# A change to a kernel

A Trainium2 kernel in Tile for eight cores. Each change is traced through the code before it is run; then its result is given, and at the end why.

## The inputs

From the reference program:

~~~python
kernel_name = 'mk_seq_preln_d1_jaxref_r8_0c5eb3'
~~~

The reference program's inputs, by name, type and shape, before any split over the cores:

~~~text
L0_attn_x: bfloat16 [32, 256, 128]
L0_attn_Wq: bfloat16 [128, 128]
L0_attn_Wk: bfloat16 [128, 128]
L0_attn_Wv: bfloat16 [128, 128]
L0_attn_Wo: bfloat16 [128, 128]
L0_ffn_gate_kernel: bfloat16 [128, 16]
L0_ffn_gate_bias: bfloat16 [16]
L0_ffn_w_gate: bfloat16 [16, 128, 64]
L0_ffn_w_up: bfloat16 [16, 128, 64]
L0_ffn_w_down: bfloat16 [16, 64, 128]
L0_ffn_sw_gate: bfloat16 [128, 128]
L0_ffn_sw_up: bfloat16 [128, 128]
L0_ffn_sw_down: bfloat16 [128, 128]
~~~

## The kernel

This version passes the check below.

~~~python
import ml_dtypes
import numpy as np
import concourse.bass as bass
import concourse.tile as tile
from concourse import mybir
from concourse.libnrt import PhysicalAddress, get_dma_mask_from_physical, logical_to_physical_core_id
from concourse.kernels.custom_comms.operand import DstId, remote_transfer
BF = mybir.dt.bfloat16
FH = mybir.dt.float16
F32 = mybir.dt.float32
ALU = mybir.AluOpType
ACTF = mybir.ActivationFunctionType
AX = mybir.AxisListType
DVE_HEADS = 5
ENG = mybir.EngineType
LIMIT = 16383.5
CORES = ("core_a", "core_b", "hbm")
def input_shard_spec():
    return {"L0_attn_x": (CORES, None, None)}
def _tables():
    ident = np.eye(128, dtype=np.float32)
    p = np.arange(128)[:, None] % 64
    up = (np.arange(128)[:, None] >= 64)
    i = np.arange(64)[None, :]
    own = (i >= p).astype(np.float32)
    nxt = (p > i).astype(np.float32)
    m0 = np.concatenate([np.where(up, nxt, own), np.where(up, own, nxt)], 1)
    m1 = np.concatenate([np.where(up, 0.0, own), np.where(up, own, nxt)], 1)
    heads = (((np.arange(128)[:, None] // 8) % 4) == np.arange(4)[None, :]).astype(np.float32)
    tie = np.broadcast_to(np.arange(16) * -1.2e-7, (128, 16)).astype(np.float32)
    j = np.arange(256)[None, :] - 128 - np.arange(128)[:, None]
    win = np.where((j <= 0) & (j > -64), 0.0, -1e30).astype(np.float32)
    return win, (np.concatenate([ident, m0, m1], 1).astype(ml_dtypes.bfloat16), ident.astype(np.float16),
            np.concatenate([heads, tie], 1).astype(np.float32))
def kernel(tc, ins, outs):
    nc = tc.nc
    out = outs[0]
    x = ins["L0_attn_x"]
    win, (tb_b, tb_h, tb_f) = _tables()
    table_b = nc.inline_tensor(tb_b, "table_b")
    table_h = nc.inline_tensor(tb_h, "table_h")
    table_f = nc.inline_tensor(tb_f, "table_f")
    table_s = nc.inline_tensor(win, "table_s")
    comb_dram = nc.dram_tensor("comb_dram", [2, 16, 512], BF)
    from contextlib import ExitStack
    with ExitStack() as es:
        const = es.enter_context(tc.sbuf_pool(name="const", bufs=1))
        work = es.enter_context(tc.sbuf_pool(name="work", bufs=2))
        big = es.enter_context(tc.psum_pool(name="big", bufs=2))
        acc = es.enter_context(tc.psum_pool(name="acc", bufs=1))
        tr = acc
        nc.scalar.preload_act_table_set("natural_log_exp_and_others")
        xs = const.tile([128, 8, 128], BF, name="xs")
        xv = x[:, :, :].rearrange("b (p k) c -> p b k c", k=2)
        xb = xs[:].rearrange("p (b k) c -> p b k c", k=2)
        wn = const.tile([128, 4, 128], BF, name="wn")
        cb_t = const.tile([128, 384], BF, name="cb_t")
        idh = const.tile([128, 128], FH, name="idh")
        cf = const.tile([128, 20], F32, name="cf")
        W = {nm: ins["L0_attn_W" + nm][:, :] for nm in "qkvo"}
        nc.sync.dma_start(out=xb[:, 0], in_=xv[:, 0])
        nc.scalar.dma_start(out=cb_t[:], in_=table_b[:, :])
        nc.gpsimd.dma_start(out=idh[:], in_=table_h[:, :])
        nc.sync.dma_start(out=wn[:, 0, :], in_=W["q"])
        nc.scalar.dma_start(out=wn[:, 1, :], in_=W["k"])
        nc.gpsimd.dma_start(out=xb[:, 2], in_=xv[:, 2])
        nc.sync.dma_start(out=xb[:, 1], in_=xv[:, 1])
        nc.scalar.dma_start(out=wn[:, 2, :], in_=W["v"])
        nc.gpsimd.dma_start(out=xb[:, 3], in_=xv[:, 3])
        nc.sync.dma_start(out=cf[:], in_=table_f[:, :])
        nc.sync.dma_start(out=wn[:, 3, :], in_=W["o"])
        gk = const.tile([128, 16], BF, name="gk")
        nc.sync.dma_start(out=gk[:], in_=ins["L0_ffn_gate_kernel"][:, :])
        gb = const.tile([128, 16], BF, name="gb")
        nc.sync.dma_start(out=gb[:], in_=ins["L0_ffn_gate_bias"][:].partition_broadcast(128))
        wg = const.tile([128, 9, 128], BF, name="wg")
        wu = const.tile([128, 9, 128], BF, name="wu")
        wd = const.tile([128, 9, 128], BF, name="wd")
        for w, a, bnm in ((wg, "w_gate", "sw_gate"), (wu, "w_up", "sw_up")):
            nc.sync.dma_start(out=w[:, 0:8, :].rearrange("p a (e m) -> p (a e) m", e=2),
                              in_=ins["L0_ffn_" + a][:, :, :].rearrange("e h m -> h e m"))
            nc.sync.dma_start(out=w[:, 8, :], in_=ins["L0_ffn_" + bnm][:, :])
        nc.sync.dma_start(out=wd[:, 0:8, :], in_=ins["L0_ffn_w_down"][:, :, :].flatten_outer_dims().rearrange("(a p) h -> p a h", p=128))
        nc.sync.dma_start(out=wd[:, 8, :], in_=ins["L0_ffn_sw_down"][:, :])
        idb = cb_t[:, 0:128]
        msk = cb_t[:, 128:384].rearrange("p (k f) -> p k f", k=2)
        vz = const.tile([128, 4, 2, 16, 9], FH, name="vz")
        vf = const.tile([128, 8, 16, 9], FH, name="vf")
        ones = const.tile([128, 1], BF, name="ones")
        smask = const.tile([128, 256], F32, name="smask")
        zero = const.tile([128, 512], BF, name="zero")
        bias = const.tile([128, 16], F32, name="bias")
        kc = const.tile([128, 4], F32, name="kc")
        nc.vector.memset(kc[:, 0:2], 1e-5)
        nc.vector.memset(kc[:, 2:4], -0.5)
        nc.vector.memset(vf[:, :, :, 8], 1.0)
        nc.vector.memset(zero[:], 0.0)
        nc.gpsimd.memset(ones[:], 1.0)
        nc.gpsimd.memset(vz[0:64, :, 1], 0.0)
        nc.gpsimd.memset(vz[64:128, :, 0], 0.0)
        xn = const.tile([128, 8, 128], FH, name="xn")
        xnT = const.tile([128, 1024], FH, name="xnT")
        kT = const.tile([128, 1024], FH, name="kT")
        qT = const.tile([128, 1024], FH, name="qT")
        qm = const.tile([128, 4, 1024], FH, name="qm")
        wt = const.tile([128, 4, 128], BF, name="wt")
        x1 = const.tile([128, 8, 128], F32, name="x1")
        xn2T = const.tile([128, 8, 128], FH, name="xn2T")
        lg = const.tile([128, 8, 16], F32, name="lg")
        rls = const.tile([128, 4, 2, 16], F32, name="rls")
        mine = const.tile([128, 8, 128], BF, name="mine")
        every = [const.tile([128, 8, 512], BF, name="every%d" % k) for k in range(2)]
        scale = float(1.0 / np.sqrt(8.0))
        st_, mv_, rs_ = {}, {}, {}
        def ln_stats(key, src):
            st = work.tile([128, 2, 6], F32, name="st", bufs=3)
            mv = work.tile([128, 2, 2], F32, name="mv", bufs=3)
            for k in range(2):
                nc.vector.bn_stats(out=st[:, k, :], in_=src[:, k, :])
                nc.vector.bn_aggr(out=mv[:, k, :], in_=st[:, k, :])
            mv_[key] = mv
        def ln_rstd(key, pool=False):
            rs = work.tile([128, 2], F32, name="rs", bufs=3)
            mv = mv_[key]
            if pool:
                nc.gpsimd.tensor_tensor(out=rs[:], in0=mv[:, :, 1], in1=kc[:, 0:2], op=ALU.add)
                nc.gpsimd.tensor_tensor(out=rs[:], in0=rs[:], in1=kc[:, 2:4], op=ALU.pow)
            else:
                nc.scalar.activation(out=rs[:], in_=mv[:, :, 1], func=ACTF.Ln, bias=kc[:, 0:1])
                nc.scalar.activation(out=rs[:], in_=rs[:], func=ACTF.Exp, scale=-0.5)
            rs_[key] = rs
        def ln_apply(key, src, dst, eng):
            for k in range(2):
                eng.tensor_scalar(out=dst[:, k, :], in0=src[:, k, :], scalar1=mv_[key][:, k, 0:1], scalar2=rs_[key][:, k:k + 1],
                                  op0=ALU.subtract, op1=ALU.mult)
        def xsb(b):
            return xs[:, 2 * b:2 * b + 2, :]
        def warm(n, dst):
            for _ in range(n):
                nc.tensor.matmul(dst, lhsT=zero[:, 0:128], rhs=zero[:, 0:dst.free_size()], start=False, stop=False, skip_group_check=True)
        hold = {"slow": False}
        def p_stats(b):
            ln_stats(("a", b), xsb(b))
        def p_rstd(b):
            ln_rstd(("a", b))
        def p_apply(b):
            ln_apply(("a", b), xsb(b), xn[:, 2 * b:2 * b + 2, :], nc.vector)
        def p_tr(b):
            xp = tr.tile([128, 2, 128], FH, name="xp", tag="pre")
            for k in range(2):
                nc.tensor.transpose(xp[:, k, :], xn[:, 2 * b + k, :], idh[:])
            hold["xp", b] = xp
        def p_xnT(b):
            sl = slice(256 * b, 256 * b + 256)
            nc.vector.tensor_copy(out=xnT[:, sl].rearrange("c (p k) -> c p k", k=2), in_=hold["xp", b][:].rearrange("c k p -> c p k"))
        def p_qk(b):
            sl = slice(256 * b, 256 * b + 256)
            qk = acc.tile([128, 2, 256], F32, name="qk", tag="pre")
            for k in range(2):
                nc.tensor.matmul(qk[:, k, :], lhsT=wt[:, k, :], rhs=xnT[:, sl], start=True, stop=True)
            hold["qk", b] = qk
        def p_v(b):
            vp = tr.tile([128, 2, 16, 8], F32, name="vp", tag="ffn" if b < 2 else "pre")
            for k in range(2):
                t = 2 * b + k
                nc.tensor.matmul(vp[:, k].rearrange("p h d -> p (h d)"), lhsT=xnT[:, 128 * t:128 * t + 128], rhs=wt[:, 2, :], start=True, stop=True)
            hold["vp", b] = vp
        def p_qT(b):
            nc.scalar.copy(out=qT[:, 256 * b:256 * b + 256], in_=hold["qk", b][:, 0, :])
        def p_kT(b, eng):
            eng(out=kT[:, 256 * b:256 * b + 256], in_=hold["qk", b][:, 1, :])
        def p_vf(b):
            nc.scalar.copy(out=vf[:, 2 * b:2 * b + 2, :, 0:8].rearrange("p t h d -> p (t h) d"), in_=hold["vp", b][:].rearrange("p t h d -> p (t h) d"))
            nc.gpsimd.tensor_copy(out=vz[0:64, b, 0], in_=vf[0:64, 2 * b])
            nc.gpsimd.tensor_copy(out=vz[64:128, b, 1], in_=vf[64:128, 2 * b])
        def p_qm(b):
            sl = slice(256 * b, 256 * b + 256)
            for j in range(4):
                nc.vector.tensor_scalar(out=qm[:, j, sl], in0=qT[:, sl], scalar1=cf[:, j:j + 1], scalar2=None, op0=ALU.mult)
        o_, pt_, s_ = {}, {}, {}
        def score(u):
            t, rr = u // 2, u % 2
            hf = t % 2
            s = big.tile([128, 2, 4, 128], F32, name="s", tag="big")
            s_[u] = s
            with tc.high_priority():
                for r2 in range(2):
                    r = 2 * rr + r2
                    rows = slice(32 * r, 32 * r + 32)
                    nc.tensor.matmul(s[0:64, r2, :, :], lhsT=kT[rows, 128 * t:128 * t + 64],
                                     rhs=qm[rows, :, 128 * t:128 * t + 128], start=True, stop=True, tile_position=(32 * r, 0))
                    lo = 128 * t + (128 if hf == 0 else 64)
                    base = qm[rows, :, lo:lo + 64]
                    rhs = bass.AP(base.tensor, base.offset, [base.ap[0], base.ap[1], [-64 if hf == 0 else 0, 2], base.ap[2]])
                    nc.tensor.matmul(s[64:128, r2, :, :].rearrange("p j (k i) -> p j k i", k=2), lhsT=kT[rows, 128 * t + 64:128 * t + 128],
                                     rhs=rhs, start=True, stop=True, tile_position=(32 * r, 64))
        def expo(u):
            pt = work.tile([128, 8, 128], BF, name="pt", bufs=4)
            pt_[u] = pt
            e = nc.scalar.activation(out=pt[:], in_=s_[u][:].rearrange("p r j c -> p (r j) c"), func=ACTF.Exp, scale=scale)
            if u >= 14:
                hold.setdefault("exps", []).append(e)
        def mask(u):
            pt = pt_[u]
            mk = msk[:, (u // 2) % 2, :].unsqueeze(1)
            for eng, a, n in ((nc.vector, 0, DVE_HEADS), (nc.gpsimd, DVE_HEADS, 8 - DVE_HEADS)):
                if n:
                    eng.tensor_tensor(out=pt[:, a:a + n, :], in0=pt[:, a:a + n, :], in1=mk.to_broadcast([128, n, 128]), op=ALU.mult)
        def values(u):
            t, rr = u // 2, u % 2
            b, hf = t // 2, t % 2
            if u % 4 == 0:
                o = acc.tile([128, 2, 16, 9], F32, name="o", tag="pre" if b == 3 else "o")
                o_[b] = o
                nc.tensor.matmul(o[:].rearrange("p t h d -> p (t h d)"), lhsT=zero[:, 0:128], rhs=zero[:, 0:288], start=True, stop=False, skip_group_check=True)
            o, pt = o_[b], pt_[u]
            for k in range(8):
                h = 8 * rr + k
                if hf == 0:
                    nc.tensor.matmul(o[0:64, :, h, :], lhsT=pt[:, k, 0:64], rhs=vz[:, b, :, h, :], start=False, stop=False, skip_group_check=True)
                    nc.tensor.matmul(o[64:128, 0, h, :], lhsT=pt[:, k, 64:128], rhs=vf[:, t, h, :], start=False, stop=True, skip_group_check=True)
                else:
                    nc.tensor.matmul(o[:, 1, h, :], lhsT=pt[:, k, :], rhs=vf[:, t, h, :], start=False, stop=True, skip_group_check=True)
        def f_norm(b):
            o = o_[b]
            rl = rls[:, b]
            nc.vector.reciprocal(out=rl, in_=o[:, :, :, 8])
            on = work.tile([128, 2, 16, 8], FH, name="on")
            nc.vector.tensor_tensor(out=on[:].rearrange("p t h d -> p (t h) d"), in0=o[:, :, :, 0:8].rearrange("p t h d -> p (t h) d"),
                                    in1=rl.rearrange("p t h -> p (t h)").unsqueeze(2).to_broadcast([128, 32, 8]), op=ALU.mult)
            hold["on", b] = on
        def f_otr(b):
            on = hold["on", b]
            op = tr.tile([128, 2, 128], FH, name="op", tag="wo")
            for k in range(2):
                nc.tensor.transpose(op[:, k, :], on[:, k].rearrange("p h d -> p (h d)"), idh[:])
            hold["op", b] = op
        def f_oT(b):
            oT = work.tile([128, 2, 128], FH, name="oT")
            nc.scalar.copy(out=oT[:], in_=hold["op", b][:])
            hold["oT", b] = oT
        def f_wo(b):
            ap = tr.tile([128, 2, 128], F32, name="ap", tag="wo")
            od = hold["oT", b][:].rearrange("c t p -> c (t p)").rearrange("c (p k) -> c k p", k=2)
            for k in range(2):
                nc.tensor.matmul(ap[:, k, :], lhsT=od[:, k, :], rhs=wt[:, 3, :], start=True, stop=True)
            hold["ap", b] = ap
        def f_x1(b):
            xb1 = x1[:, 2 * b:2 * b + 2, :]
            nc.vector.tensor_tensor(out=xb1, in0=hold["ap", b][:], in1=xsb(b), op=ALU.add)
            ln_stats(("f", b), xb1)
        def f_rstd(b):
            ln_rstd(("f", b), pool=(b >= 2 and not hold["slow"]))
        def f_apply(b):
            xn2 = work.tile([128, 2, 128], FH, name="xn2")
            ln_apply(("f", b), x1[:, 2 * b:2 * b + 2, :], xn2, nc.vector)
            hold["xn2", b] = xn2
        def f_tr(b):
            xp2 = tr.tile([128, 2, 128], FH, name="xp2", tag="ffn")
            for k in range(2):
                nc.tensor.transpose(xp2[:, k, :], hold["xn2", b][:, k, :], idh[:])
            hold["xp2", b] = xp2
        def f_xT(b):
            nc.vector.tensor_copy(out=xn2T[:, 2 * b:2 * b + 2, :], in_=hold["xp2", b][:])
        def f_lg(b):
            lp = tr.tile([128, 2, 16], F32, name="lp", tag="ffn")
            for k in range(2):
                nc.tensor.matmul(lp[:, k, :], lhsT=xn2T[:, 2 * b + k, :], rhs=gk[:], start=True, stop=True)
            hold["lp", b] = lp
        def f_sig(b):
            lb = lg[:, 2 * b:2 * b + 2, :]
            if b >= 2 or hold["slow"]:
                nc.scalar.activation(out=lb, in_=hold["lp", b][:], func=ACTF.Tanh, scale=0.5)
            else:
                e = nc.scalar.activation(out=lb, in_=hold["lp", b][:], func=ACTF.Exp, scale=-1.0)
                hold.setdefault("exps", []).append(e)
        def f_sg2(b):
            lb = lg[:, 2 * b:2 * b + 2, :]
            if b >= 2 or hold["slow"]:
                nc.vector.tensor_scalar(out=lb, in0=lb, scalar1=0.5, scalar2=0.5, op0=ALU.mult, op1=ALU.add)
            else:
                nc.vector.tensor_scalar(out=lb, in0=lb, scalar1=1.0, scalar2=None, op0=ALU.add)
                nc.vector.reciprocal(out=lb, in_=lb)
        cbs = [const.tile([128, 8, 512], BF, name="cb%d" % k) for k in range(2)]
        def router(hb):
            T = 4
            e = lg[:, 4 * hb:4 * hb + 4, :]
            sc = work.tile([128, T, 16], F32, name="sc")
            nc.vector.tensor_tensor(out=sc[:], in0=e, in1=bias[:].unsqueeze(1).to_broadcast([128, T, 16]), op=ALU.add)
            yield
            s2 = sc[:].rearrange("p t (g k) -> p (t g) k", k=2)
            hi = work.tile([128, T * 8], F32, name="hi")
            ps = work.tile([128, T * 8], F32, name="ps")
            nc.vector.tensor_tensor(out=hi[:], in0=s2[:, :, 0], in1=s2[:, :, 1], op=ALU.max)
            yield
            nc.vector.tensor_tensor(out=ps[:], in0=s2[:, :, 0], in1=s2[:, :, 1], op=ALU.add)
            yield
            h2 = hi[:].rearrange("p (g k) -> p g k", k=2)
            p2 = ps[:].rearrange("p (g k) -> p g k", k=2)
            gs = work.tile([128, T * 4], F32, name="gs")
            nc.vector.tensor_tensor(out=gs[:], in0=h2[:, :, 0], in1=h2[:, :, 1], op=ALU.add)
            yield
            nc.vector.tensor_tensor(out=gs[:], in0=gs[:], in1=p2[:, :, 0], op=ALU.max)
            yield
            nc.vector.tensor_tensor(out=gs[:], in0=gs[:], in1=p2[:, :, 1], op=ALU.max)
            yield
            g2 = gs[:].rearrange("p (g k) -> p g k", k=2)
            gh = work.tile([128, T * 2], F32, name="gh")
            gl = work.tile([128, T * 2], F32, name="gl")
            nc.vector.tensor_tensor(out=gh[:], in0=g2[:, :, 0], in1=g2[:, :, 1], op=ALU.max)
            yield
            nc.vector.tensor_tensor(out=gl[:], in0=g2[:, :, 0], in1=g2[:, :, 1], op=ALU.min)
            yield
            gh2 = gh[:].rearrange("p (g k) -> p g k", k=2)
            gl2 = gl[:].rearrange("p (g k) -> p g k", k=2)
            ta = work.tile([128, T], F32, name="ta")
            tb = work.tile([128, T], F32, name="tb")
            nc.vector.tensor_tensor(out=ta[:], in0=gh2[:, :, 0], in1=gh2[:, :, 1], op=ALU.min)
            yield
            nc.vector.tensor_tensor(out=tb[:], in0=gl2[:, :, 0], in1=gl2[:, :, 1], op=ALU.max)
            yield
            nc.vector.tensor_tensor(out=ta[:], in0=ta[:], in1=tb[:], op=ALU.max)
            yield
            gm = work.tile([128, T, 4], F32, name="gm")
            nc.vector.tensor_tensor(out=gm[:], in0=gs[:].rearrange("p (t g) -> p t g", g=4),
                                    in1=ta[:].unsqueeze(2).to_broadcast([128, T, 4]), op=ALU.is_ge)
            yield
            mk = work.tile([128, T, 16], F32, name="mk")
            nc.vector.tensor_tensor(out=mk[:].rearrange("p t (g k) -> p (t g) k", k=4), in0=sc[:].rearrange("p t (g k) -> p (t g) k", k=4),
                                    in1=gm[:].rearrange("p t g -> p (t g)").unsqueeze(2).to_broadcast([128, T * 4, 4]), op=ALU.mult)
            yield
            t8 = work.tile([128, T, 8], F32, name="t8")
            for t in range(T):
                nc.vector.max(out=t8[:, t, :], in_=mk[:, t, :])
            yield
            sm = work.tile([128, T], F32, name="sm")
            nc.vector.tensor_reduce(out=sm[:], in_=t8[:, :, 0:4], axis=AX.X, op=ALU.add)
            yield
            nc.vector.tensor_scalar(out=sm[:], in0=sm[:], scalar1=1e-20, scalar2=None, op0=ALU.add)
            yield
            nc.vector.reciprocal(out=sm[:], in_=sm[:])
            yield
            ge = work.tile([128, T, 16], F32, name="ge")
            nc.vector.tensor_tensor(out=ge[:], in0=mk[:], in1=t8[:, :, 3:4].to_broadcast([128, T, 16]), op=ALU.is_ge)
            yield
            nc.vector.scalar_tensor_tensor(out=ge[:], in0=ge[:], scalar=2.5, in1=mk[:], op0=ALU.mult, op1=ALU.mult)
            yield
            cw = work.tile([128, 16, T], BF, name="cw")
            nc.vector.tensor_tensor(out=cw[:].rearrange("p e t -> p t e"), in0=ge[:], in1=sm[:].unsqueeze(2).to_broadcast([128, T, 16]), op=ALU.mult)
            yield
            cp = acc.tile([64, 128], BF, name="cp", tag="ffn")
            nc.tensor.transpose(cp[:], cw[:].rearrange("p e t -> p (e t)"), idb)
            cT = work.tile([64, 128], BF, name="cT")
            nc.vector.tensor_copy(out=cT[:], in_=cp[:])
            yield
            queue = nc.scalar if hold["slow"] else nc.sync
            queue.dma_start(out=comb_dram[hb].rearrange("e (t p) -> (e t) p", p=128), in_=cT[:])
            cb = cbs[hb]
            v = comb_dram[hb].rearrange("(a e) n -> e a n", e=2)
            for a0 in (0, 4):
                for sd in range(2):
                    queue.dma_start(out=cb[64 * sd:64 * sd + 64, a0:a0 + 4, :], in_=v[sd, a0:a0 + 4].unsqueeze(0).to_broadcast([64, 4, 512]))
        gu_, hh_, y_ = {}, {}, {}
        def gate_up(hb, a):
            rhs = xn2T[:, 4 * hb:4 * hb + 4, :].rearrange("p t c -> p (t c)")
            if "gus" in hold:
                gu_[hb, a] = hold["gus"][moe.index((hb, a)) % 2]
            else:
                gu_[hb, a] = big.tile([128, 2, 512], F32, name="gu", tag="big")
            gu = gu_[hb, a]
            nc.tensor.matmul(gu[:, 0, :], lhsT=wg[:, a, :], rhs=rhs, start=True, stop=True)
            nc.tensor.matmul(gu[:, 1, :], lhsT=wu[:, a, :], rhs=rhs, start=True, stop=True)
        def hidden(hb, a):
            gu = gu_[hb, a]
            sg = work.tile([128, 512], BF, name="sg", bufs=6)
            act = nc.scalar.activation(out=sg[:], in_=gu[:, 0, :], func=ACTF.Silu)
            for other in () if hold["slow"] else hold["exps"]:
                tc.add_manual_dep(act.ins, other.ins.name, mybir.DependencyInfo(mybir.DependencyClass.NoSync, mybir.DependencyReason.DATA))
            if not hold["slow"] or hb == 0:
                hh_[hb, a] = work.tile([128, 512], BF, name="hh", bufs=20)
            hh = hh_[hb, a]
            if hb == 0 or a not in (4, 7):
                ub = work.tile([128, 512], BF, name="ub", bufs=6)
                nc.scalar.copy(out=ub[:], in_=gu[:, 1, :])
                eng = nc.gpsimd if a in ((3, 0, 2, 5, 4), (8, 3, 2))[hb] and not hold["slow"] else nc.vector
                eng.tensor_tensor(out=hh[:], in0=ub[:], in1=sg[:], op=ALU.mult)
            else:
                nc.vector.tensor_tensor(out=hh[:], in0=gu[:, 1, :], in1=sg[:], op=ALU.mult)
        def combine(hb, a):
            hh = hh_[hb, a]
            if a < 8:
                nc.vector.tensor_tensor(out=hh[:], in0=hh[:], in1=cbs[hb][:, a, :], op=ALU.mult)
        def down(hb, a, first, last):
            if first:
                y = acc.tile([128, 4, 128], F32, name="y", tag=("o", "pre")[hb])
                y_[hb] = y
                nc.tensor.matmul(y[:].rearrange("p t c -> p (t c)"), lhsT=zero[:, 0:128], rhs=zero[:], start=True, stop=False, skip_group_check=True)
            y, hh = y_[hb], hh_[hb, a]
            for t in range(4):
                nc.tensor.matmul(y[:, t, :], lhsT=hh[:, 128 * t:128 * t + 128], rhs=wd[:, a, :], start=False, stop=last, skip_group_check=True)
            if last:
                nc.vector.tensor_tensor(out=mine[:, 4 * hb:4 * hb + 4, :], in0=y[:], in1=x1[:, 4 * hb:4 * hb + 4, :], op=ALU.add)
        cc = es.enter_context(tc.collective(replica_groups=[list(range(8))], shared_outs=[every[0][:], every[1][:]], sems=14))
        ov = out[:, :, :].rearrange("(r h b) (p k) c -> h p r b (k c)", r=8, h=2, k=2)
        def send(hb):
            src = mine[:, 4 * hb:4 * hb + 4, :]
            flat = src.rearrange("p t c -> p (t c)")
            for arm in tc.SwitchCoreId([ENG.Pool, ENG.SP]):
                rank = arm.logical % 8
                root = logical_to_physical_core_id(arm.logical - rank, arm.node_id_4, trn_type="TRN2")
                if rank:
                    pa = PhysicalAddress.from_phys(root)
                    cc.remote_dma_fused([remote_transfer(dst_ids=[DstId(rid=pa.rid, pnc=pa.pnc)],
                                                         dma_engine_mask=get_dma_mask_from_physical(arm.pa.phys, root),
                                                         remote_sem=cc.sems[7 * hb + rank - 1].sem, src=flat, dst=every[hb][:, rank, :])])
                else:
                    cc.wait_entry_barrier(synchronizes=[])
                    nc.sync.dma_start(out=ov[hb, :, 0], in_=src.rearrange("p (b k) c -> p b (k c)", k=2))
                    for r in range(1, 8):
                        peer = logical_to_physical_core_id(arm.logical + r, arm.node_id_4, trn_type="TRN2")
                        got = every[hb][:, r, :]
                        cc.wait_inc(cc.sems[7 * hb + r - 1], bin(get_dma_mask_from_physical(peer, arm.pa.phys)).count("1"), acquire=[got])
                        nc.sync.dma_start(out=ov[hb, :, r], in_=got.rearrange("p (b f) -> p b f", b=2))
        def slow_attention(b, sbufs):
            o = acc.tile([128, 2, 16, 9], F32, name="o", tag="o")
            o_[b] = o
            nc.tensor.matmul(o[:].rearrange("p t h d -> p (t h d)"), lhsT=zero[:, 0:128], rhs=zero[:, 0:288], start=True, stop=False, skip_group_check=True)
            for hf in range(2):
                t = 2 * b + hf
                for r in range(4):
                    rows = slice(32 * r, 32 * r + 32)
                    kts = range(1 - hf, 2)
                    k0 = 128 * kts[0]
                    s = sbufs[r % 2][:].rearrange("p a (j k) -> p (a j) k", k=256)
                    for j in range(4):
                        nc.tensor.matmul(s[:, j, k0:256], lhsT=qm[rows, j, 128 * t:128 * t + 128],
                                         rhs=kT[rows, 128 * t - 128 + k0:128 * t + 128], start=True, stop=True, tile_position=(32 * r, 0))
                    sm = work.tile([128, 4, 256], F32, name="slow_s")
                    mx = work.tile([128, 4], F32, name="slow_m")
                    pq = work.tile([128, 4, 256], FH, name="slow_p")
                    n = 256 - k0
                    nc.vector.tensor_scalar(out=sm[:, :, k0:256], in0=s[:, :, k0:256], scalar1=scale, scalar2=None, op0=ALU.mult)
                    nc.vector.tensor_tensor(out=sm[:, :, k0:256], in0=sm[:, :, k0:256], in1=smask[:, k0:256].unsqueeze(1).to_broadcast([128, 4, n]), op=ALU.add)
                    nc.vector.tensor_reduce(out=mx[:], in_=sm[:, :, k0:256], axis=AX.X, op=ALU.max)
                    nc.vector.tensor_tensor(out=sm[:, :, k0:256], in0=sm[:, :, k0:256], in1=mx[:].unsqueeze(2).to_broadcast([128, 4, n]), op=ALU.subtract)
                    nc.scalar.activation(out=pq[:, :, k0:256], in_=sm[:, :, k0:256], func=ACTF.Exp)
                    pp = acc.tile([128, 2, 4, 128], FH, name="slow_pp", tag="wo")
                    pT = work.tile([128, 2, 4, 128], FH, name="slow_pT")
                    for kt in kts:
                        for j in range(4):
                            nc.tensor.transpose(pp[:, kt, j, :], pq[:, j, 128 * kt:128 * kt + 128], idh[:])
                    nc.vector.tensor_copy(out=pT[:, kts[0]:2], in_=pp[:, kts[0]:2])
                    for kt in kts:
                        for j in range(4):
                            nc.tensor.matmul(o[:, hf, 4 * r + j, :], lhsT=pT[:, kt, j, :], rhs=vf[:, t - 1 + kt, 4 * r + j, :],
                                             start=False, stop=kt == 1, skip_group_check=True)
        def slow_path(done):
            hold["slow"] = True
            nc.scalar.dma_start(out=smask[:], in_=table_s[:, :])
            bufs = hold["gus"]
            for b in range(4):
                slow_attention(b, bufs)
                for f in (f_norm, f_otr, f_oT, f_wo, f_x1, f_rstd, f_apply, f_tr, f_xT, f_lg, f_sig, f_sg2):
                    f(b)
            for hb in range(2):
                for _ in router(hb):
                    pass
            for i, (hb, a) in enumerate(moe[:done]):
                gate_up(hb, a)
                hidden(hb, a)
                if hb == 0:
                    combine(hb, a)
                    down(hb, a, a == order[0], a == order[-1])
            for k in range(done, min(done + 2, len(moe))):
                gate_up(*moe[k])
            hold["slow"] = False
        with tc.manual_schedule(engines={ENG.PE, ENG.SP}):
            idle = acc.tile([128, 512], F32, name="idle", tag="o")
            nc.tensor.matmul(idle[:], lhsT=zero[:, 0:128], rhs=zero[:], start=True, stop=True, skip_group_check=True)
            warm(4, idle[:])
            wtp = tr.tile([128, 4, 128], BF, name="wtp", tag="wo")
            for k in range(3):
                nc.tensor.transpose(wtp[:, k, :], wn[:, k, :], idb)
            warm(1, idle[:])
            p_stats(0)
            p_rstd(0)
            nc.scalar.copy(out=wt[:, 0:3, :], in_=wtp[:, 0:3, :])
            p_apply(0)
            p_tr(0)
            warm(3, idle[:])
            p_xnT(0)
            p_qk(0)
            p_v(0)
            warm(4, idle[:])
            p_qT(0)
            p_kT(0, nc.vector.tensor_copy)
            p_qm(0)
            score(0)
            score(1)
            expo(0)
            p_stats(1)
            p_rstd(1)
            p_apply(1)
            p_tr(1)
            warm(1, idle[:])
            p_xnT(1)
            p_qk(1)
            p_vf(0)
            p_qT(1)
            p_kT(1, nc.scalar.copy)
            mask(0)
            p_qm(1)
            p_v(1)
            expo(1)
            nc.tensor.transpose(wtp[:, 3, :], wn[:, 3, :], idb)
            p_vf(1)
            nc.scalar.copy(out=wt[:, 3, :], in_=wtp[:, 3, :])
            warm(2, idle[:])
            mask(1)
            nc.gpsimd.tensor_add(out=bias[:], in0=cf[:, 4:20], in1=gb[:])
        with tc.manual_schedule(engines={ENG.SP}):
            act, dve, pe = {}, {}, {}
            def at(d, step, f, *a):
                d.setdefault(step, []).append((f, a))
            for b in (2, 3):
                z = 4 * (b - 2)
                at(dve, z, p_stats, b)
                at(act, z + 1, p_rstd, b)
                at(dve, z + 2, p_apply, b)
                at(pe, z + 2, p_tr, b)
                at(dve, z + 3, p_xnT, b)
                at(pe, z + 3, p_qk, b)
                at(pe, z + 3, p_v, b)
                at(act, z + 4, p_qT, b)
                at(act, z + 4, p_kT, b, nc.scalar.copy)
                at(act, z + 4, p_vf, b)
                at(dve, z + 5, p_qm, b)
            for b in range(4):
                z = 4 * b
                for d, k, f in ((dve, 5, f_norm), (pe, 5, f_otr), (act, 6, f_oT), (pe, 6, f_wo), (dve, 7, f_x1), (act, 8, f_rstd),
                                (dve, 8, f_apply), (pe, 8, f_tr), (dve, 9, f_xT), (pe, 9, f_lg), (act, 10, f_sig), (dve, 10, f_sg2)):
                    at(d, z + k, f, b)
            def run(d, step):
                for f, a in d.get(step, []):
                    if a[0] == 3 and step > 12:
                        with tc.high_priority():
                            f(*a)
                    else:
                        f(*a)
            order = (8, 1, 3, 0, 2, 5, 4, 6, 7)
            moe = [(hb, a) for hb in range(2) for a in order]
            LAG = 7
            gi = [0]
            chains = []
            def drain(n):
                for _ in range(n):
                    if chains:
                        try:
                            next(chains[0])
                        except StopIteration:
                            chains.pop(0)
            def gate_next():
                if gi[0] < len(moe):
                    gate_up(*moe[gi[0]])
                    gi[0] += 1
            for u in range(16):
                if u > 1:
                    expo(u)
                if u + 2 < 16:
                    score(u + 2)
                run(act, u)
                run(dve, u)
                if u >= 14:
                    gate_next()
                if u > 1:
                    mask(u)
                if u > 0:
                    values(u - 1)
                run(pe, u)
            with tc.block(schedule_with_timeline_sim=True):
                values(15)
                for u in range(16, 25):
                    run(act, u)
                    run(dve, u)
                    run(pe, u)
                    if u == 16:
                        for _ in router(0):
                            pass
                with tc.high_priority():
                    for _ in router(1):
                        pass
                rf = rls[:].rearrange("p b t h -> p (b t h)")
                okt = work.tile([128, 128], F32, name="okt")
                cnt = work.tile([128, 1], F32, name="cnt")
                nc.vector.tensor_scalar(out=okt[:], in0=rf, scalar1=1e-25, scalar2=None, op0=ALU.is_ge)
                nc.vector.scalar_tensor_tensor(out=okt[:], in0=rf, scalar=1e25, in1=okt[:], op0=ALU.is_le, op1=ALU.mult)
                nc.vector.tensor_reduce(out=cnt[:], in_=okt[:], axis=AX.X, op=ALU.add)
                cnb = work.tile([128, 1], BF, name="cnb")
                nc.vector.tensor_copy(out=cnb[:], in_=cnt[:])
                fl = acc.tile([1, 1], F32, name="fl", tag="ffn")
                nc.tensor.matmul(fl[:], lhsT=cnb[:], rhs=ones[:], start=True, stop=True)
                fi = const.tile([1, 1], mybir.dt.int32, name="fi")
                nc.vector.tensor_scalar(out=fi[:], in0=fl[:], scalar1=LIMIT, scalar2=None, op0=ALU.is_ge)
                def moe_step(i):
                    if i < len(moe):
                        hidden(*moe[i])
                        gate_next()
                    if i >= LAG:
                        hb, a = moe[i - LAG]
                        combine(hb, a)
                        down(hb, a, a == order[0], a == order[-1])
                def rest(i0):
                    send(0)
                    for i in range(i0, len(moe) + LAG):
                        moe_step(i)
                    send(1)
                split = 9 + LAG
                for i in range(split):
                    moe_step(i)
                    if i == 8:
                        flag = nc.values_load(fi[0:1, 0:1], min_val=0, max_val=1)
            g0 = gi[0]
            hold["gus"] = sorted((gu_[moe[k]] for k in (split, split + 1)), key=lambda g: g is not gu_[moe[split + split % 2]])
            with tc.If(flag > 0) as cond:
                rest(split)
            gi[0] = g0
            with cond.Else():
                slow_path(split)
                rest(split)
~~~

## The check

Each version is built for the chip and then run in the instruction-level simulator with its race detector on. The run must end, and the outputs must be finite and agree with the reference within bounds. A version can fail by a data race, a semaphore race, a deadlock, NaN or inf, wrong values, a read of memory that it has not written, or a refusal by the build. The simulator fills memory that was never written with NaN and refuses most reads of bytes that still belong to an earlier tile. Tile gives a tile its slot at its first write; tiles of one tag take their slots in the order in which the code first writes them, while other ready work may be reordered; a deadlock over slots is found when the kernel is built. The race detector takes semaphore waits and drains, with what follows from them, as order. Queue order serves between TensorE's matmuls and transposes, except in the row-tile case below; on another engine it does not order a compute instruction's write after an earlier compute instruction's read, whatever the distance. It also counts as data races, when nothing orders them, two engines on one PSUM bank and 32-partition quadrant, reads included; two matmuls from different row tiles of one tiling mode into one bank and quadrant; and two Pool instructions in which different Q7 cores both read or both write the same 16 partitions, the cores being counted from each operand's start partition. A wait on an engine's compute instruction covers its earlier compute instructions. Most reads of SBUF or PSUM bytes last written under another tensor's name are refused, padding included.

## Change 1, to the kernel above

~~~diff
--- before.py
+++ after.py
@@ -41,7 +41,9 @@
     table_h = nc.inline_tensor(tb_h, "table_h")
     table_f = nc.inline_tensor(tb_f, "table_f")
     table_s = nc.inline_tensor(win, "table_s")
-    comb_dram = nc.dram_tensor("comb_dram", [2, 16, 512], BF)
+    pk = (np.arange(128)[:, None, None, None] == (16 * np.arange(8)[:, None] + 8 * (np.arange(128)[None, :] >= 64))[None, None] + np.arange(4)[:, None, None])
+    table_p = nc.inline_tensor(pk.astype(ml_dtypes.bfloat16), "table_p")
+    comb_dram = nc.dram_tensor("comb_dram", [128, 128], BF)
     from contextlib import ExitStack
     with ExitStack() as es:
         const = es.enter_context(tc.sbuf_pool(name="const", bufs=1))
@@ -82,6 +84,8 @@
             nc.sync.dma_start(out=w[:, 8, :], in_=ins["L0_ffn_" + bnm][:, :])
         nc.sync.dma_start(out=wd[:, 0:8, :], in_=ins["L0_ffn_w_down"][:, :, :].flatten_outer_dims().rearrange("(a p) h -> p a h", p=128))
         nc.sync.dma_start(out=wd[:, 8, :], in_=ins["L0_ffn_sw_down"][:, :])
+        pick = const.tile([128, 4, 8, 128], BF, name="pick")
+        nc.sync.dma_start(out=pick[:], in_=table_p[:, :, :, :])
         idb = cb_t[:, 0:128]
         msk = cb_t[:, 128:384].rearrange("p (k f) -> p k f", k=2)
         vz = const.tile([128, 4, 2, 16, 9], FH, name="vz")
@@ -281,10 +285,17 @@
             else:
                 nc.vector.tensor_scalar(out=lb, in0=lb, scalar1=1.0, scalar2=None, op0=ALU.add)
                 nc.vector.reciprocal(out=lb, in_=lb)
-        cbs = [const.tile([128, 8, 512], BF, name="cb%d" % k) for k in range(2)]
-        def router(hb):
-            T = 4
-            e = lg[:, 4 * hb:4 * hb + 4, :]
+        cbs = {1: const.tile([128, 8, 512], BF, name="cb1")}
+        cT = const.tile([128, 128], BF, name="cT")
+        cp_ = {}
+        def spread(a):
+            cbp = acc.tile([128, 4, 128], F32, name="cbp", tag=("wo", "pre")[order.index(a) % 2])
+            cp_[a] = cbp
+            for t in range(4):
+                nc.tensor.matmul(cbp[:, t, :], lhsT=pick[:, t, a, :], rhs=cT[:], start=True, stop=True)
+        def router():
+            T = 8
+            e = lg[:]
             sc = work.tile([128, T, 16], F32, name="sc")
             nc.vector.tensor_tensor(out=sc[:], in0=e, in1=bias[:].unsqueeze(1).to_broadcast([128, T, 16]), op=ALU.add)
             yield
@@ -348,18 +359,16 @@
             cw = work.tile([128, 16, T], BF, name="cw")
             nc.vector.tensor_tensor(out=cw[:].rearrange("p e t -> p t e"), in0=ge[:], in1=sm[:].unsqueeze(2).to_broadcast([128, T, 16]), op=ALU.mult)
             yield
-            cp = acc.tile([64, 128], BF, name="cp", tag="ffn")
+            cp = acc.tile([128, 128], BF, name="cp", tag="ffn")
             nc.tensor.transpose(cp[:], cw[:].rearrange("p e t -> p (e t)"), idb)
-            cT = work.tile([64, 128], BF, name="cT")
             nc.vector.tensor_copy(out=cT[:], in_=cp[:])
             yield
             queue = nc.scalar if hold["slow"] else nc.sync
-            queue.dma_start(out=comb_dram[hb].rearrange("e (t p) -> (e t) p", p=128), in_=cT[:])
-            cb = cbs[hb]
-            v = comb_dram[hb].rearrange("(a e) n -> e a n", e=2)
-            for a0 in (0, 4):
+            queue.dma_start(out=comb_dram[:, :], in_=cT[:])
+            v = comb_dram[:, :].rearrange("(a e h t) p -> h e a (t p)", e=2, h=2, t=4)
+            for hb, a0 in ((1, 0), (1, 4)):
                 for sd in range(2):
-                    queue.dma_start(out=cb[64 * sd:64 * sd + 64, a0:a0 + 4, :], in_=v[sd, a0:a0 + 4].unsqueeze(0).to_broadcast([64, 4, 512]))
+                    queue.dma_start(out=cbs[hb][64 * sd:64 * sd + 64, a0:a0 + 4, :], in_=v[hb, sd, a0:a0 + 4].unsqueeze(0).to_broadcast([64, 4, 512]))
         gu_, hh_, y_ = {}, {}, {}
         def gate_up(hb, a):
             rhs = xn2T[:, 4 * hb:4 * hb + 4, :].rearrange("p t c -> p (t c)")
@@ -389,7 +398,12 @@
         def combine(hb, a):
             hh = hh_[hb, a]
             if a < 8:
-                nc.vector.tensor_tensor(out=hh[:], in0=hh[:], in1=cbs[hb][:, a, :], op=ALU.mult)
+                if hb == 0:
+                    nc.vector.tensor_tensor(out=hh[:], in0=cp_[a][:].rearrange("p t c -> p (t c)"), in1=hh[:], op=ALU.mult)
+                    if order.index(a) + 2 < 9 and a != 8:
+                        spread(order[order.index(a) + 2])
+                else:
+                    nc.vector.tensor_tensor(out=hh[:], in0=hh[:], in1=cbs[hb][:, a, :], op=ALU.mult)
         def down(hb, a, first, last):
             if first:
                 y = acc.tile([128, 4, 128], F32, name="y", tag=("o", "pre")[hb])
@@ -462,9 +476,10 @@
                 slow_attention(b, bufs)
                 for f in (f_norm, f_otr, f_oT, f_wo, f_x1, f_rstd, f_apply, f_tr, f_xT, f_lg, f_sig, f_sg2):
                     f(b)
-            for hb in range(2):
-                for _ in router(hb):
-                    pass
+            for _ in router():
+                pass
+            spread(order[1])
+            spread(order[2])
             for i, (hb, a) in enumerate(moe[:done]):
                 gate_up(hb, a)
                 hidden(hb, a)
@@ -549,7 +564,7 @@
                         f(*a)
             order = (8, 1, 3, 0, 2, 5, 4, 6, 7)
             moe = [(hb, a) for hb in range(2) for a in order]
-            LAG = 7
+            LAG = 9
             gi = [0]
             chains = []
             def drain(n):
@@ -563,32 +578,31 @@
                 if gi[0] < len(moe):
                     gate_up(*moe[gi[0]])
                     gi[0] += 1
-            for u in range(16):
-                if u > 1:
-                    expo(u)
-                if u + 2 < 16:
-                    score(u + 2)
-                run(act, u)
-                run(dve, u)
-                if u >= 14:
-                    gate_next()
-                if u > 1:
-                    mask(u)
-                if u > 0:
-                    values(u - 1)
-                run(pe, u)
             with tc.block(schedule_with_timeline_sim=True):
+                for u in range(16):
+                    if u > 1:
+                        expo(u)
+                    if u + 2 < 16:
+                        score(u + 2)
+                    run(act, u)
+                    run(dve, u)
+                    if u >= 14:
+                        gate_next()
+                    if u > 1:
+                        mask(u)
+                    if u > 0:
+                        values(u - 1)
+                    run(pe, u)
                 values(15)
                 for u in range(16, 25):
                     run(act, u)
                     run(dve, u)
                     run(pe, u)
-                    if u == 16:
-                        for _ in router(0):
-                            pass
                 with tc.high_priority():
-                    for _ in router(1):
+                    for _ in router():
                         pass
+                    spread(order[1])
+                    spread(order[2])
                 rf = rls[:].rearrange("p b t h -> p (b t h)")
                 okt = work.tile([128, 128], F32, name="okt")
                 cnt = work.tile([128, 1], F32, name="cnt")
@@ -620,7 +634,7 @@
                     if i == 8:
                         flag = nc.values_load(fi[0:1, 0:1], min_val=0, max_val=1)
             g0 = gi[0]
-            hold["gus"] = sorted((gu_[moe[k]] for k in (split, split + 1)), key=lambda g: g is not gu_[moe[split + split % 2]])
+            hold["gus"] = [big.tile([128, 2, 512], F32, name="gu", tag="big") for _ in range(2)]
             with tc.If(flag > 0) as cond:
                 rest(split)
             gi[0] = g0
~~~

### Trace

1. The diff in order.
 - Adds inline `table_p` [128,4,8,128] BF; `comb_dram` becomes [128,128].
 - Adds SBUF tile `pick`, loaded on SP.
 - `cbs` keeps only `cb1`; adds const `cT` [128,128]; `spread` writes F32 `cbp` under tags `wo`/`pre`.
 - `router` handles all eight t at once (T = 8) and `cp` becomes [128,128].
 - DRAM bounce feeds `cbs[1]` only.
 - `combine` for hb 0 reads `cp_[a]` and calls `spread` two places ahead.
 - Slow path: one router, two spreads.
 - LAG 7 to 9, so `split` is 18.
 - Main u loop moves into the timeline block.
 - `hold["gus"]` becomes two fresh `big` tiles.

2. Does the selector pick the right rows? `cw` is [128,16,8], flattened `(e t)`, so the transpose puts expert e, tile t in row 8e+t of `cT`. `pk` broadcasts [128,1,1,1] against [1,1,8,128] plus [4,1,1]: axes p,t,a,m. It is one where p = 16a + 8(m>=64) + t. For a=3, m=70, t=2: 48+8+2 = 58; expert 2a+1 = 7 gives 8*7+2 = 58. For a=7, m=127, t=3: 112+8+3 = 123 = 8*15+3. The weights put expert 2a in columns 0-63 and 2a+1 in 64-127, which matches. Output columns are t*128+p, the order of `xn2T` flattened. Equal.

3. Does the DRAM view agree? `"(a e h t) p -> h e a (t p)"` reads row 16a+8e+4h+t. For h=1 this is expert 2a+e, tile 4+t. `v[hb, sd, a0:a0+4]` is [4,512], broadcast to 64 partitions. t stride 128 and p stride 1 merge. `cbs[1]` is wholly written by four DMAs. Key 0 is never read: `combine` takes the PSUM branch for hb 0.

4. Router at T = 8: `hi` 64 columns, `gs` 32, `gh` 16, `ta` 8, `gm` [8,4], `t8` loops eight times. `e = lg[:]` is [128,8,16]; f_sg2(3) writes the last part at step 22, before the router in code. Tile makes the reads wait. All shapes hold.

5. Is `cbp` legal? [128,4,128] F32 is 2048 B, one bank. Four matmuls with `start=True` share the bank. The PSUM page of the Trainium skill says `first_mm` clears the bits of the whole bank but not data; each column range gets a single matmul, so nothing later accumulates on it. `combine` reads in0 from PSUM and in1 from SBUF and writes BF to SBUF: only one PSUM input, on VectorE. All 128 rows of `cT` are written by the copy before use, so zero weights meet no NaN. `pick` is filled by its own DMA.

6. PSUM totals: `big` 2 x 2 banks, `acc` tags pre, ffn, o, wo one each: 8 banks, unchanged. SBUF: `pick` 8192 B replaces `cb0` 8192 B; router temporaries grow by a few KiB. The kernel's total stands far below 208 KiB.

7. Can the spread chain block a tag? order = (8,1,3,0,2,5,4,6,7). Initial spreads: index 1 to `pre`, 2 to `wo`. Combine of index 1 (i=10) reads its `cbp`, then spreads index 3 to `pre`; index 2 spreads 4 to `wo`; index 6 spreads 8 to `wo`; indices 7 and 8 spread nothing. Each new tile comes after the last read of its predecessor in the tag. Before them `pre` held o for b=3 (read by f_norm(3)) and `wo` held ap (read by f_x1(3)), both earlier in code. y for hb 1 takes `pre` at i=18, after index 7's combine at i=16. y for hb 0 takes `o` at i=9. `cp` and then `fl` use `ffn` in order. No cycle.

8. Run the step counts. gate_next runs at u=14 and 15, then in i=0..15; gi stops at 18. hidden runs i=0..17. combine/down for moe[0..8] run i=9..17, so `mine` for hb 0 is complete before `send(0)`. `rest(18)` runs i=18..26: moe[9..17], first at 18, last at 26. `hh` needs 18 slots of 20. `gu` tiles: moe[9] is gated at i=7 and needs xT(3), step 21, already in code. The `big` tag goes s15, gu0, gu1 and on, each gu freed by hidden.

9. Does moving the u loop upset manual order? PE is not manual there, either before or after. The Silu instructions keep NoSync edges behind `exps` (expo 14, 15 and f_sig(0), f_sig(1)), all written earlier. SP order is router write, four loads, then send. Accumulation into `o` starts with the zero matmul covering the tile, so the write-after-write dependencies keep it first. Pool copies into `vz` touch disjoint halves. Tile orders the rest.

10. `gus`: are the fresh tiles written before a read, and is there a slot? moe[18] would not exist, so the old lookup is gone. All 18 `gu` tiles are last read by hidden before the If, leaving both slots free. In the If arm gi=18, so no access to them. In the Else arm `slow_attention` first writes `s[:, j, k0:256]` by matmul and reads exactly that range. Row tiles r=0 and r=2 share a buffer, with VectorE reads between them, waited on by semaphore. The tiles are made outside but first written inside one arm; the printed lines show no rule against that.

11. Slow arm: `done`=18. Spreads precede the loop; combine runs for hb 0 only and respreads as in step 7. hb 0 allocates nine new `hh` beside nine live hb 1 ones: 18 of 20. hb 1 rewrites its old `hh` tiles uncombined, then `rest` combines them with reloaded `cbs[1]`. `range(18, 18)` is empty. `cT` and `comb_dram` are rewritten after their earlier readers, which Tile tracks.

12. Weighing: nothing found is a fault. The riskiest new access is the write of the fresh `gus` tiles inside Else; it is closed by the last `gu` reads in `hidden` before the If. The riskiest data change, `cp_[a]`, is closed by the index match of step 2. The forecast is that it ends with matching outputs, with some doubt about slot handling across the arms.

Verdict before the run: it passes the check (chance of passing: 77 in 100).

### Result

The version passed the check.

## Why change 1 passed

A near version deadlocked:

~~~text
concourse.bass_interp.DeadlockException: Deadlock detected!
Tile cbp_854 (needed by I-855, InstMatmult from kernel.py::295) is waiting for a slot of tag 'pre' of pool 'acc' (bufs=1); all of that tag's slots are held by o_671.
If the tiles on a line above must be live at the same time, raise bufs= for their tag or give some of them another tag.
Core 0, ins I-856, InstMatmult from kernel.py::295 deadlocked waiting for instruction I-855, InstMatmult from kernel.py::295 to start in instruction I-856
Core 0, ins I-857, InstMatmult from kernel.py::295 deadlocked waiting for instruction I-855, InstMatmult from kernel.py::295 to start in instruction I-857
[cut]
~~~

From that version to this one:

~~~diff
--- before.py
+++ after.py
@@ -579,19 +579,19 @@
                     gate_up(*moe[gi[0]])
                     gi[0] += 1
-            for u in range(16):
-                if u > 1:
-                    expo(u)
-                if u + 2 < 16:
-                    score(u + 2)
-                run(act, u)
-                run(dve, u)
-                if u >= 14:
-                    gate_next()
-                if u > 1:
-                    mask(u)
-                if u > 0:
-                    values(u - 1)
-                run(pe, u)
             with tc.block(schedule_with_timeline_sim=True):
+                for u in range(16):
+                    if u > 1:
+                        expo(u)
+                    if u + 2 < 16:
+                        score(u + 2)
+                    run(act, u)
+                    run(dve, u)
+                    if u >= 14:
+                        gate_next()
+                    if u > 1:
+                        mask(u)
+                    if u > 0:
+                        values(u - 1)
+                    run(pe, u)
                 values(15)
                 for u in range(16, 25):
~~~

The weakest place is tag `pre` of pool `acc`, which has one slot. `o` for b=3 takes it at the first matmul of `values(12)` (u=13). The last accesses to it, `values(15)` and `f_norm(3)` (step 17), were already inside `tc.block(schedule_with_timeline_sim=True)`. The new `spread(order[1])` asks for the same tag inside that block. In the passing kernel, the next user of `pre` was `y` for hb 1 at i=16, after the block.

The near version differs only in that the u loop stands before the block. Its build stopped with `cbp_854` waiting for `pre`, "held by o_671"; that is this `o`, since `values` gives an `o` tile the tag `pre` only for b=3 and `slow_attention` uses tag `o`. The deciding rule comes from the message: a tile cannot start while its tag's only slot is held. In this version the loop's 16 trips stand in the block, so the first write, last read and successor of that `o` are scheduled together.

Why the split kept the slot held is not printed. A blanket ban on freeing outside tiles does not fit: the `gu` tiles of u=14 and 15 were opened outside and freed inside by `hidden`, and that kernel passes. `o` differs in also being written on both sides. No run isolates this.

On a chip. No chip run of this version is shown, and a pass in the simulator leaves that open.

The trace in hindsight. The forecast was right. Step 7 came closest: it lists `pre` as "held o for b=3 (read by f_norm(3))" and clears it by code order. The near version has that same code order and deadlocks, so the ground was insufficient. Step 9 took up the moved loop but tested manual order, exponent edges and Pool copies, never slots held across the block's edge.

Recounted: `split` 18, `y` for hb 1 at i=18, 18 of 20 `hh` slots, `pick` 8192 B. 

The pass settles the doubt of step 10 about building tiles made before the If and first written in Else. Whether the Else arm ran is not shown.

To carry over. When a change adds a user of a one-slot tag inside a separately scheduled block, check on which side of the block's edge the slot's current holder is first written and last used; code order alone does not show that the slot comes free.
